# A change to a kernel

A Trainium2 kernel in raw Bass. Each change is traced through the code before it is run; then its result is given, and at the end why.

## The inputs

The reference program's inputs, by name, type and shape:

~~~text
L0_attn_hidden_states: float32 [1, 4096, 256]
L0_attn_Wq: float32 [256, 256]
L0_attn_bq: float32 [256]
L0_attn_Wk: float32 [256, 256]
L0_attn_bk: float32 [256]
L0_attn_Wv: float32 [256, 256]
L0_attn_bv: float32 [256]
L0_attn_Wo: float32 [256, 256]
L0_attn_bo: float32 [256]
L0_attn_rel_W: float32 [3, 512]
L0_attn_rel_b: float32 [3]
L0_attn_logical_bias: float32 [16, 3]
L0_attn_gate_W: float32 [16, 256]
L0_attn_gate_b: float32 [16]
L0_ffn_Wg: float32 [256, 8]
L0_ffn_W1: float32 [8, 256, 1024]
L0_ffn_b1: float32 [8, 1024]
L0_ffn_W2: float32 [8, 1024, 256]
L0_ffn_b2: float32 [8, 256]
~~~

## The kernel

This version passes the check below. Parts that the changes do not touch are left out, as marked.

~~~python
from contextlib import ExitStack
import concourse.bass as bass
from concourse import mybir
F32 = mybir.dt.float32
F16 = mybir.dt.float16
U32 = mybir.dt.uint32
I32 = mybir.dt.int32
ALU = mybir.AluOpType
ACT = mybir.ActivationFunctionType
AX = mybir.AxisListType
P = 128
S, D, H, HD = 4096, 256, 16, 16
NT = S // P
KC = D // P
PAIRS = H // 2
HH = H // 2
NB, BI = 8, 16
IS = P // 2
JU = 512
UNITS = S // JU
SPU = 2 * JU // P
STEPS = 2 * NT
VW = HD + 1
VPAD = H * VW + 15
E, F, TOP = 8, 1024, 2
FT = F // P
TB = 512
BT = TB // P
NBLK = (TOP * S - E) // TB + E
PAD = NT // 2
GT = 4
GROUPS = NT // GT
EPS = 1e-5
EXP_MAX = 43.0
M_ROW = 6 * BI
ROWS = M_ROW + BI
MXU = S // 512
PAIRN = PAIRS * MXU
MX_RING = 3
AHEAD = 16
START = 2 * (PAIRN + AHEAD)
OUT_AT = 1
M_UNIT = 6
R_AHEAD, D_AHEAD = 4, 3
CLAMP_SLOT, ACC_SLOT = 1, 0
UNROLL, LOOPS = 10, 3
C_MAPS = (12, 13)
def step_ring(jt, slot):
    return START + 4 * jt + 2 * slot + (1 if jt > OUT_AT else 0)
def step_bank(jt, slot):
    return step_ring(jt, slot) % MX_RING
OUT_RING = START + 4 * OUT_AT + 4
OUT_BANK = OUT_RING % MX_RING
def in_chunks(eng, chunk):
    with eng.Fori(0, LOOPS) as turn:
        for n in range(UNROLL):
            chunk(turn * UNROLL + n, n % 2, turn * (UNROLL // 2) + n // 2 + 1, False)
    for c in range(LOOPS * UNROLL, NT):
        chunk(c, c % 2, c // 2 + 1, c == NT - 1)
def by_block(tokens):
    return tokens.rearrange("o (t i b) d -> (o b) i t d", i=BI, b=NB)
def bank_owner(jobs, n, ring=8):
    if n < ring:
        return None
    eng = jobs[n - ring]
    return eng, sum(1 for e in jobs[:n - ring + 1] if e == eng)
def identity_into(nc, pool, t, zeroed, made):
    nc.gpsimd.memset(t, 0.0).then_inc(zeroed, 1)
    pool.wait_ge(zeroed, 1)
    nc.gpsimd.affine_select(out=t, in_=t, compare_op=ALU.not_equal, fill=1.0, base=0,
                            pattern=[[-1, P]], channel_multiplier=1).then_inc(made, 1)
def project_inputs(nc, kst, vp, hidden, wqT, bq, wkT, bk, wvT, bv, relT, rel_b, lbT, gwT, gate_b,
                   q_dram, c_dram, const_dram, dj_dram):
    with ExitStack() as ctx:
        def sb(name, shape, dt=F32):
            return ctx.enter_context(nc.sbuf_tensor("a_" + name, shape, dt))
        def sem(name):
            return ctx.enter_context(nc.semaphore("a_" + name))
        ps = ctx.enter_context(nc.psum_tensor("a_ps", [P, 8, 512], F32))
# ... lines 80 to 123 left out
        at = {job: n for n, job in enumerate(kinds)}
        qk_order = [j for k, j in kinds if k == "QK"]
        freed = {"act": act_job, "dve": dve_job}
        N_W = 14
        block = ctx.enter_context(nc.Block())
        def act_before(n):
            return sum(1 for e in jobs[:n] if e == "act")
        def dve_before(n):
            return sum(1 for e in jobs[:n] if e == "dve")
        def parts_of(m):
            return {2: own_room, 3: rooms[:, 0], 0: rooms[:, 1], 1: own_room}[m]
        @block.sync
        def _(sp):
# ... lines 137 to 157 left out
            for part, t in ((0, chi), (1, chi), (2, clo)):
                for k in range(2):
                    for b in range(NB):
                        sp.dma_start(c_dram[:, part, k].rearrange("x (i b) h -> b i x h", b=NB)[b],
                                     t[BI * b:BI * b + BI, k]).then_inc(stored, 16)
            for j in range(8):
                sp.wait_ge(act_job, act_before(at["DJ", j]) + 1)
# ... lines 165 to 167 left out
            for m in (2, 3):
                sp.wait_ge(k_filled[m], 16 * 32)
            sp.wait_ge(stored, 16 * (32 + 1 + 6 * NB))
        @block.gpsimd
        def _(pool):
            identity_into(nc, pool, ident[:, :], zeroed, ident_made)
            nc.gpsimd.memset(vp[:, :, 0:H * VW].rearrange("p t (h w) -> p t h w", w=VW)[:, :, :, HD:VW], 1.0).then_inc(ones_made, 1)
            nc.gpsimd.memset(vp[:, :, H * VW:VPAD], 0.0).then_inc(ones_made, 1)
        @block.vector
        def _(dve):
            chain = [0]
            def link(ins):
                chain[0] += 1
                ins.then_inc(dve_step, 1)
                dve.wait_ge(dve_step, chain[0])
            def normalise(q):
                dve.wait_ge(std_done, q + 1)
                link(nc.vector.reciprocal(rstd[:, 8 * q:8 * q + 8], std[:, 8 * q:8 * q + 8]))
                for t in range(8 * q, 8 * q + 8):
                    nc.vector.tensor_scalar(x[:, t], x[:, t], mv[:, t, 0:1], rstd[:, t:t + 1], ALU.subtract,
                                            ALU.mult).then_inc(xn_done, 1)
# ... lines 189 to 203 left out
            def coefficients():
# ... lines 205 to 208 left out
                nc.vector.tensor_tensor(consts[:, :, 4:4 + H], gate[:, :, :],
                                        mb[:, :].unsqueeze(1).broadcast_to([P, NT, H]), ALU.mult).then_inc(consts_done, 1)
                for k in range(2):
                    link(nc.vector.tensor_tensor(g[:, :, 0:H], gate[:, :, :],
                                                 lbd[:, k].unsqueeze(1).broadcast_to([P, NT, H]), ALU.mult))
                    link(nc.vector.tensor_copy(chi[:, k], g[:, :, 0:H]))
                    nc.vector.tensor_tensor(clo[:, k], g[:, :, 0:H], chi[:, k], ALU.subtract).then_inc(c_done, 1)
                    dve.wait_ge(c_done, k + 1)
            def job(n):
# ... lines 218 to 221 left out
                if kind == "QK":
                    m, tb = j // 8, j % 8
                    cols = slice(tb * 512, tb * 512 + 512)
                    dve.wait_ge(hi_done, qk_order.index(j) + 1)
                    if j == 8:
# ... lines 227 to 234 left out
                if kind == "V":
                    if j == 0:
                        dve.wait_ge(ones_made, 2)
                    dst = vp[:, 2 * j:2 * j + 2, 0:H * VW].rearrange("p t (h w) -> p t h w", w=VW)
                    for t in range(2):
                        ins = nc.vector.tensor_tensor(dst[:, t, :, 0:HD],
                                                      bank[:, t * D:t * D + D].rearrange("p (h w) -> p h w", w=HD),
                                                      bvb[:, :].rearrange("p (h w) -> p h w", w=HD), ALU.add)
                    ins.then_inc(dve_job, 1)
                if kind == "G":
                    w = NT // 2 * (H + 4)
                    nc.vector.tensor_tensor(g[:, j * 16:j * 16 + 16, :],
                                            bank[:, 0:w].rearrange("p (t n) -> p t n", n=H + 4),
                                            gb[:, :].unsqueeze(1).broadcast_to([P, 16, H + 4]), ALU.add).then_inc(dve_job, 1)
            done = 0
            for q in range(6):
                if q < 4:
                    dve.wait_ge(x_in[q], 16 * NB)
                    for t in range(8):
                        nc.vector.bn_stats(stats[:, t], x[:, 8 * q + t]).then_inc(dve_step, 1)
# ... lines 255 to 276 left out
        def _(act):
            for dst, src in ((wq[:, 1], wkT.rearrange("(c p) n -> p c n", p=P)),
# ... lines 279 to 290 left out
                             (bvb[:, :], bv.partition_broadcast(P))):
                act.dma_start(dst, src, allow_slow_non_contiguous=True).then_inc(w_in, 16)
            def deviations(q):
                act.wait_ge(var_done, q + 1)
                nc.scalar.activation(std[:, 8 * q:8 * q + 8], rstd[:, 8 * q:8 * q + 8], ACT.Sqrt).then_inc(std_done, 1)
# ... lines 296 to 336 left out
        def _(pe):
            pe.wait_ge(ident_made, 1)
            for n, (kind, j) in enumerate(kinds):
# ... lines 340 to 342 left out
                if kind == "T":
                    c, tb = j % 2, j // 2
                    pe.wait_ge(xn_done, 4 * tb + 4)
                    for t in range(4):
                        ins = pe.transpose(ps[:, n % 8, t * P:t * P + P], x[:, 4 * tb + t, c * P:c * P + P], ident[:, :])
                if kind == "QK":
                    m, tb = j // 8, j % 8
# ... lines 350 to 356 left out
                    for c in range(KC):
                        ins = pe.matmul(ps[:, n % 8, :], wq[:, m // 2, c, (m % 2) * P:(m % 2) * P + P],
                                        xnT[:, c, tb * 512:tb * 512 + 512], start=(c == 0), stop=(c == KC - 1))
                if kind == "G":
                    if j == 0:
                        pe.wait_ge(wts_done, 10)
                    for t in range(16):
                        tile = 16 * j + t
                        for c in range(KC):
                            ins = pe.matmul(ps[:, n % 8, t * (H + 4):(t + 1) * (H + 4)], xnT[:, c, tile * P:tile * P + P],
                                            gw[:, c, :], start=(c == 0), stop=(c == KC - 1))
                if kind == "DJ":
                    for c in range(KC):
                        ins = pe.matmul(ps[0:3, n % 8, :], wdj[:, c, :], xnT[:, c, j * 512:j * 512 + 512],
                                        start=(c == 0), stop=(c == KC - 1))
                if kind == "V":
                    for t in range(2):
                        tile = 2 * j + t
                        for c in range(KC):
                            ins = pe.matmul(ps[:, n % 8, t * D:t * D + D], xnT[:, c, tile * P:tile * P + P],
                                            wv[:, c, :], start=(c == 0), stop=(c == KC - 1))
                ins.then_inc(pe_job, 1)
def attend(nc, kst, vp, dj_dram, q_dram, c_dram, const_dram, m_dram, att_dram):
    with ExitStack() as ctx:
        def sb(name, shape, dt=F32):
            return ctx.enter_context(nc.sbuf_tensor("b_" + name, shape, dt))
        def sem(name):
            return ctx.enter_context(nc.semaphore("b_" + name))
        sc = ctx.enter_context(nc.psum_tensor("b_sc", [P, 2, 2, 512], F32))
        mx = ctx.enter_context(nc.psum_tensor("b_mx", [P, MX_RING, 512], F32))
        acc = ctx.enter_context(nc.psum_tensor("b_acc", [P, 4, P], F32))
        dj = sb("dj", [P, 2, 3, JU])
        rst = sb("rst", [ROWS, 2, NB, JU], F16)
        pr = sb("pr", [P, 2, 2, HH * P])
        qm = sb("qm", [P, 2, 2, PAIRS, P], F16)
        qx = sb("qx", [P, 2, PAIRS, P], F16)
        cm = sb("cm", [ROWS, 2, 2, NB, HH, BI], F16)
        cval = sb("cval", [ROWS, 2, NB, H], F16)
        eye = sb("eye", [ROWS, BI], F16)
        ident = sb("ident", [P, P])
        const = sb("const", [P, 2, H + 4])
# ... lines 398 to 407 left out
        names = ("zeroed", "ident_made", "eye_made", "q_zeroed", "ones_made", "att_zeroed",
                 "q_in", "qx_in0", "qx_in1", "m_out", "m_in", "dj_in0", "dj_in1", "const_in0", "const_in1", "cval_in0", "cval_in1", "c_made",
                 "scores_ready", "p_ready", "pv_done", "mx_ready", "mx_used", "m_step", "m_neg",
                 "d_ready", "e_ready", "sum_ready", "ln_ready", "r_ready", "hi_ready", "lo_ready",
                 "r_in0", "r_in1",
# ... lines 413 to 415 left out
        def waited(sp):
            sp.sem_inc(s["sp_waited"], 1)
        def parts_twice(x, ab, part):
            return q_dram[bass.ds(x, 1), ab, part].rearrange("o r q t -> o r (q t)").broadcast_to([2, BI, PAIRS * P])
        def sp_q(sp, x, par):
            for ab in range(2):
                for part in range(2):
                    row = 64 * ab + 32 * part
                    sp.dma_start(qm[row:row + 32, par, ab].rearrange("r q t -> r (q t)"),
                                 parts_twice(x, ab, part)).then_inc(s["q_in"], 16)
        def sp_qx(sp, x, par):
            for ab in range(2):
                for part in range(2):
                    row = 64 * ab + 32 * part
                    sp.dma_start(qx[row:row + 32, par].rearrange("r q t -> r (q t)"),
                                 parts_twice(x, ab, part)).then_inc(s[f"qx_in{par}"], 16)
        def sp_dj(sp, u):
            sp.dma_start(dj[:, u % 2], dj_dram[:, u * JU:u * JU + JU].partition_broadcast(P)).then_inc(s[f"dj_in{u % 2}"], 16)
        def sp_consts(sp, x, par):
            sp.dma_start(cval[0:M_ROW, par].rearrange("r b h -> r (b h)"),
                         c_dram[bass.ds(x, 1)].rearrange("o a k (i b) h -> (o a k i) (b h)", b=NB)).then_inc(s[f"cval_in{par}"], 16)
            sp.dma_start(const[:, par, 0:4],
                         const_dram[bass.ds(x, 1)].rearrange("o (b i) n -> (o i) b n", b=NB)[:, :, 0:4]).then_inc(s[f"const_in{par}"], 16)
            sp.dma_start(const[:, par, 4:4 + H],
                         const_dram[bass.ds(x, 1)].rearrange("o p n -> (o p) n")[:, 4:4 + H]).then_inc(s[f"const_in{par}"], 16)
        def sp_r(sp, x, u, k):
            sp.wait_ge(s["lo_ready"], 16 * x + 2 * u + k + 1)
            waited(sp)
            for part, t in enumerate((rhi, rlo, rhi)):
                row = 32 * part + BI * k
                sp.dma_start(rst[row:row + BI, u % 2], t[:, 2 * (u % 2) + k, :]).then_inc(s[f"r_in{u % 2}"], 16)
        def sp_att(sp, c):
            sp.wait_ge(s["att_made"], c + 1)
            waited(sp)
            sp.dma_start(att_dram[bass.ds(c, 1)].rearrange("o p n -> (o p) n"),
                         att[:, :, :].rearrange("p h w -> p (h w)")).then_inc(s["att_out"], 16)
        def sp_m_out(sp, x):
            sp.wait_ge(s["m_neg"], x + 1)
            waited(sp)
            sp.dma_start(m_dram[:, :], m16[:, :]).then_inc(s["m_out"], 16)
        def sp_m_in(sp, x, par):
            sp.wait_ge(s["m_out"], 16 * x + 16)
            waited(sp)
            sp.dma_start(cval[M_ROW:M_ROW + BI, par], m_dram.rearrange("(b i) h -> i b h", i=BI)).then_inc(s["m_in"], 16)
        @block.sync
        def _(sp):
# ... lines 462 to 470 left out
            sp.dma_start(att_dram[0], att[:, :, :].rearrange("p h w -> p (h w)")).then_inc(s["att_out"], 16)
            for u in range(2, 4):
                sp.wait_ge(s["d_ready"], 4 * (u - 1))
                sp_dj(sp, u)
            for k in range(2):
                sp_r(sp, 0, 0, k)
            sp_m_out(sp, 0)
            sp_m_in(sp, 0, 0)
            def chunk(c, par, nth, last):
                more = not last and not (isinstance(c, int) and c + 2 >= NT)
                for u in range(UNITS):
                    sp.wait_ge(s["scores_ready"], STEPS * c + max(SPU * u, 1))
                    waited(sp)
                    for k in range(2):
                        if u + 1 < UNITS:
                            sp_r(sp, c, u + 1, k)
                        elif not last:
                            sp_r(sp, c + 1, 0, k)
                    if u + 4 < UNITS or not last:
                        sp.wait_ge(s["d_ready"], 32 * c + 4 * u + 12)
                        waited(sp)
                        sp_dj(sp, (u + 4) % UNITS)
                    if u == 1:
                        sp_att(sp, c)
                    if u == 2 and not last:
                        sp_q(sp, c + 1, 1 - par)
                    if u == 3 and more:
                        sp.wait_ge(s["c_made"], 2 * c + 2)
                        waited(sp)
                        sp_qx(sp, c + 2, par)
                    if u == M_UNIT and not last:
                        sp_m_out(sp, c + 1)
                        sp_m_in(sp, c + 1, 1 - par)
                    if u + 1 == UNITS and more:
                        sp_consts(sp, c + 2, par)
            in_chunks(sp, chunk)
            sp_att(sp, NT)
            sp.wait_ge(s["att_out"], 16 * NT + 32)
        def pool_c(pool, x, par, nth, half):
            if half == 0:
                pool.wait_ge(s[f"cval_in{par}"], 16 * nth)
                pool.wait_ge(s["m_in"], 16 * (x + 1))
                if not (isinstance(x, int) and x < 2):
                    pool.wait_ge(s["scores_ready"], STEPS * (x - 1))
            nc.gpsimd.tensor_tensor(cm[:, par, half],
                                    cval[:, par, :, HH * half:HH * half + HH].unsqueeze(3).broadcast_to([ROWS, NB, HH, BI]),
                                    eye[:, :].unsqueeze(1).unsqueeze(1).broadcast_to([ROWS, NB, HH, BI]),
                                    ALU.mult).then_inc(s["c_made"], 1)
        def pool_r(pool, x, g):
            u, k = g // 2, g % 2
            n = 16 * x + g
            pool.wait_ge(s["e_ready"], 2 * n + 2)
            nc.gpsimd.tensor_tensor(ex[:, k, 0], ex[:, k, 0], ex[:, k, 1], ALU.add).then_inc(s["sum_ready"], 1)
            pool.wait_ge(s["r_ready"], n + 1)
            if not (isinstance(x, int) and x == 0 and u < 2):
                pool.wait_ge(s[f"r_in{u % 2}"], 96 * (UNITS // 2 * x + u // 2))
            pool.sem_inc(s["pool_waited"], 1)
            slot = 2 * (u % 2) + k
            nc.gpsimd.tensor_copy(rhi[:, slot], ex[:, k, 0]).then_inc(s["hi_ready"], 1)
            pool.wait_ge(s["hi_ready"], n + 1)
            nc.gpsimd.tensor_tensor(rlo[:, slot], ex[:, k, 0], rhi[:, slot], ALU.subtract).then_inc(s["lo_ready"], 1)
        @block.gpsimd
        def _(pool):
            identity_into(nc, pool, ident[:, :], s["zeroed"], s["ident_made"])
            nc.gpsimd.memset(qm[:, :, :, :, :], 0.0).then_inc(s["q_zeroed"], 1)
            nc.gpsimd.memset(att[:, :, :], 0.0).then_inc(s["att_zeroed"], 1)
            nc.gpsimd.memset(eye[:, :], 0.0).then_inc(s["eye_made"], 1)
            for n in range(ROWS // BI):
                pool.wait_ge(s["eye_made"], n + 1)
                nc.gpsimd.affine_select(out=eye[:, :], in_=eye[:, :], compare_op=ALU.not_equal, fill=1.0,
                                        base=-BI * n, pattern=[[-1, BI]], channel_multiplier=1).then_inc(s["eye_made"], 1)
            pool.wait_ge(s["eye_made"], ROWS // BI + 1)
            for g in range(R_AHEAD):
                pool_r(pool, 0, g)
            for half in range(2):
                pool_c(pool, 0, 0, 1, half)
            def chunk(c, par, nth, last):
                for turn in range(2 * UNITS):
                    g = turn + R_AHEAD
                    if g < 2 * UNITS:
                        pool_r(pool, c, g)
                    elif not last:
                        pool_r(pool, c + 1, g - 2 * UNITS)
                    if turn in C_MAPS and not last:
                        pool_c(pool, c + 1, 1 - par, nth + par, C_MAPS.index(turn))
            in_chunks(pool, chunk)
        def act_r_exp(act, x, n):
            g, k = 16 * x + n, n % 2
            act.wait_ge(s["d_ready"], 2 * g + 2)
            if not (isinstance(g, int) and g < 2):
                act.wait_ge(s["lo_ready"], g - 1)
            for i, sign in enumerate(((1.0, 1.0), (-1.0, 1.0))[k]):
                nc.scalar.activation(ex[:, k, i], dl[:, k, i], ACT.Exp, scale=sign).then_inc(s["e_ready"], 1)
        def act_r_inv(act, x, n):
            g, k = 16 * x + n, n % 2
            act.wait_ge(s["sum_ready"], g + 1)
            nc.scalar.activation(ex[:, k, 0], ex[:, k, 0], ACT.Ln, bias=1.0).then_inc(s["ln_ready"], 1)
            act.wait_ge(s["ln_ready"], g + 1)
            nc.scalar.activation(ex[:, k, 0], ex[:, k, 0], ACT.Exp, scale=-1.0).then_inc(s["r_ready"], 1)
        @block.scalar
        def _(act):
# ... lines 572 to 575 left out
            def chunk(c, par, nth, last):
                for jt in range(NT):
                    for half in range(2):
                        act.wait_ge(s["scores_ready"], STEPS * c + 2 * jt + half + 1)
                        nc.scalar.activation(pr[:, jt % 2, half, :], sc[:, half].rearrange("p a b -> p (a b)"),
                                             ACT.Exp).then_inc(s["p_ready"], 1)
                    g = jt // 2 + R_AHEAD
                    if g < 2 * UNITS:
                        (act_r_inv if jt % 2 else act_r_exp)(act, c, g)
                    elif not last:
                        (act_r_inv if jt % 2 else act_r_exp)(act, c + 1, g - 2 * UNITS)
            in_chunks(act, chunk)
        def dve_d(dve, x, par, nth, g, n):
# ... lines 589 to 593 left out
            done = 2 * (16 * x + g) + n
            if not (isinstance(done, int) and done < 4):
                dve.wait_ge(s["e_ready"], done - 3)
            d, b, limit, op = (((0, 0, EXP_MAX, ALU.min), (1, 1, EXP_MAX, ALU.min)),
# ... lines 598 to 600 left out
        def dve_pair(dve, x, n, bank):
            for ab in range(2):
                dve.wait_ge(s["mx_ready"], 2 * PAIRN * x + 2 * n + ab + 1)
                head, part = 2 * (n // MXU) + ab, n % MXU
                nc.vector.tensor_reduce(mxp[:, head, part:part + 1], mx[:, (bank + ab) % MX_RING, :], AX.X,
                                        ALU.max).then_inc(s["mx_used"], 1)
        def dve_m(dve, x, par, nth):
            dve.wait_ge(s["mx_used"], 2 * PAIRN * (x + 1))
            nc.vector.tensor_reduce(mrow[:, :], mxp[:, :, :], AX.X, ALU.max).then_inc(s["m_step"], 1)
            dve.wait_ge(s["m_step"], x + 1)
            if not (isinstance(x, int) and x == 0):
                dve.wait_ge(s["m_in"], 16 * x)
            nc.vector.scalar_tensor_tensor(out=m16[:, :], in0=mrow[:, :], scalar=-1.0, in1=const[:, par, 4:4 + H],
                                           op0=ALU.mult, op1=ALU.subtract).then_inc(s["m_neg"], 1)
        def dve_acc(dve, c):
            dve.wait_ge(s["pv_done"], NT * c + NT)
            dve.wait_ge(s["o_turned"], c + 1)
            nc.vector.tensor_copy(oT[:, :, :], acc[:, :, :]).then_inc(s["acc_read"], 1)
        def dve_out(dve, c):
            dve.wait_ge(s["o_turned"], c + 1)
            t = mx[:, OUT_BANK, :].rearrange("p (g w) -> p g w", w=32)
            nc.vector.reciprocal(rl[:, :], t[:, :, HD]).then_inc(s["att_step"], 1)
            dve.wait_ge(s["att_step"], c + 1)
            dve.wait_ge(s["att_out"], 16 * c + 16)
            nc.vector.tensor_tensor(att[:, :, :], t[:, :, 0:HD], rl[:, :].unsqueeze(2).broadcast_to([P, H, HD]),
                                    ALU.mult).then_inc(s["att_made"], 1)
        @block.vector
        def _(dve):
            nc.vector.memset(oT[:, :, :], 1.0).then_inc(s["acc_read"], 1)
            nc.vector.memset(rst[M_ROW:M_ROW + BI, :, :, :], 1.0).then_inc(s["ones_made"], 1)
            for n in range(PAIRN):
                if n % 2 == 0 and n < 2 * R_AHEAD:
                    for k in range(2):
                        dve_d(dve, 0, 0, 1, n // 2, k)
                dve_pair(dve, 0, n, 2 * n)
            dve_m(dve, 0, 0, 1)
            for n in range(AHEAD):
                dve_pair(dve, 1, n, 2 * PAIRN + 2 * n)
            for n in range(D_AHEAD):
                dve_d(dve, 0, 0, 1, R_AHEAD + n // 2, n % 2)
            def chunk(c, par, nth, last):
                more = not last and not (isinstance(c, int) and c + 2 >= NT)
                for jt in range(NT):
                    for slot in range(2):
                        n = 2 * jt + slot + AHEAD
                        if n < PAIRN and not last:
                            dve_pair(dve, c + 1, n, step_bank(jt, slot))
                        elif n >= PAIRN and more:
                            dve_pair(dve, c + 2, n - PAIRN, step_bank(jt, slot))
                        if slot == CLAMP_SLOT:
                            g, k = R_AHEAD + (jt + D_AHEAD) // 2, (jt + D_AHEAD) % 2
                            if g < 2 * UNITS:
                                dve_d(dve, c, par, nth, g, k)
                            elif not last:
                                dve_d(dve, c + 1, 1 - par, nth + par, g - 2 * UNITS, k)
                        if n + 1 == PAIRN and not last:
                            dve_m(dve, c + 1, 1 - par, nth + par)
                        if jt == NT - 1 and slot == ACC_SLOT:
                            dve_acc(dve, c)
                    if jt == OUT_AT:
                        dve_out(dve, c)
            in_chunks(dve, chunk)
            dve_out(dve, NT)
        def pe_scores(pe, c, par, jt, half):
            u, j0 = jt // 4, jt % 4 * P
            if jt == 0 and half == 0:
                pe.wait_ge(s["q_in"], 64 * c + 64)
            if not (isinstance(c, int) and c == 0 and jt == 0):
                pe.wait_ge(s["p_ready"], STEPS * c + 2 * jt + half - 1)
            for p in range(4):
                pair = 4 * half + p
                for side in range(2):
                    pe.matmul(sc[:, half, side, p * P:p * P + P], kst[:, pair, jt * P:jt * P + P],
                              qm[:, par, :, pair, side * IS:side * IS + IS], start=(p == 0), stop=False,
                              skip_group_check=True)
            if jt == 0:
                pe.wait_ge(s["c_made"], 2 * c + half + 1)
            if jt % 4 == 0 and half == 0:
                pe.wait_ge(s[f"r_in{u % 2}"], 96 * (UNITS // 2 * c + u // 2 + 1))
            for b in range(NB):
                side, i0 = b // (NB // 2), b % (NB // 2) * BI
                out = sc[:, half, side, :].rearrange("p (h i) -> p h i", h=HH)[:, :, i0:i0 + BI]
                ins = pe.matmul(out, rst[:, u % 2, b, j0:j0 + P], cm[:, par, half, b], start=False,
                                stop=(b % (NB // 2) == NB // 2 - 1), skip_group_check=True)
            ins.then_inc(s["scores_ready"], 1)
        def pe_pair(pe, x, par, nth, n, bank):
            pair, j0 = n // MXU, n % MXU * 512
            if n == 0:
                pe.wait_ge(s[f"qx_in{par}"], 64 * nth)
            for ab in range(2):
                rows = slice(64 * ab, 64 * ab + 64)
                pe.matmul(mx[:, (bank + ab) % MX_RING, :], qx[rows, par, pair, :], kst[rows, pair, j0:j0 + 512],
                          start=True, stop=True).then_inc(s["mx_ready"], 1)
        def pe_step_pair(pe, c, par, nth, jt, slot, last, more):
            n = 2 * jt + slot + AHEAD
            if n < PAIRN and not last or n >= PAIRN and more:
                unit = 2 * PAIRN * c + START + 4 * jt + 2 * slot
                since = step_ring(jt, slot) - OUT_RING
                pe.wait_ge(s["mx_used"], unit if since == 1 else unit - 1)
                if since == 3:
                    pe.wait_ge(s["att_made"], c + 1)
            if n < PAIRN and not last:
                pe_pair(pe, c + 1, 1 - par, nth + par, n, step_bank(jt, slot))
            elif n >= PAIRN and more:
                pe_pair(pe, c + 2, par, nth + 1, n - PAIRN, step_bank(jt, slot))
        def pe_pv(pe, c, jt):
            if jt == 0:
                pe.wait_ge(s["acc_read"], c + 1)
            for half in range(2):
                pe.wait_ge(s["p_ready"], STEPS * c + 2 * jt + half + 1)
                for k in range(HH):
                    h = HH * half + k
                    ins = pe.matmul(acc[32 * (h % 4):32 * (h % 4) + 32, h // 4, :], vp[:, jt, VW * h:VW * h + 32],
                                    pr[:, jt % 2, half].rearrange("p (a h i) -> p h a i", a=2, h=HH)[:, k],
                                    start=(jt == 0 and half == 0 and k < 4), stop=(jt == NT - 1), skip_group_check=True)
            ins.then_inc(s["pv_done"], 1)
        def pe_out(pe, c, used):
            pe.wait_ge(s["mx_used"], used)
            pe.wait_ge(s["acc_read"], c + 1)
            for g in range(4):
                ins = pe.transpose(mx[:, OUT_BANK, g * P:g * P + P], oT[:, g, :], ident[:, :])
            ins.then_inc(s["o_turned"], 1)
        @block.tensor
        def _(pe):
            pe.wait_ge(s["ident_made"], 1)
            for x, count in ((0, PAIRN), (1, AHEAD)):
                for n in range(count):
                    if 2 * PAIRN * x + 2 * n >= MX_RING - 1:
                        pe.wait_ge(s["mx_used"], 2 * PAIRN * x + 2 * n - 1)
                    pe_pair(pe, x, x, 1, n, 2 * PAIRN * x + 2 * n)
            pe.wait_ge(s["ones_made"], 1)
            for half in range(2):
                pe_scores(pe, 0, 0, 0, half)
            def chunk(c, par, nth, last):
                more = not last and not (isinstance(c, int) and c + 2 >= NT)
                for jt in range(NT):
                    if jt < NT - 1:
                        for half in range(2):
                            pe_scores(pe, c, par, jt + 1, half)
                    elif not last:
                        for half in range(2):
                            pe_scores(pe, c + 1, 1 - par, 0, half)
                    pe_step_pair(pe, c, par, nth, jt, 0, last, more)
                    pe_pv(pe, c, jt)
                    pe_step_pair(pe, c, par, nth, jt, 1, last, more)
                    if jt == OUT_AT:
                        pe_out(pe, c, 2 * PAIRN * NT if last else 2 * PAIRN * c + START + 4 * jt + 2)
            in_chunks(pe, chunk)
            pe_out(pe, NT, 2 * PAIRN * NT)
def experts(nc, hidden, woT, bo, wg, w1, b1, w2, b2, att_dram, xs_dram, ys_dram, out):
    with ExitStack() as ctx:
        def sb(name, shape, dt=F32):
            return ctx.enter_context(nc.sbuf_tensor("c_" + name, shape, dt))
        def sem(name):
            return ctx.enter_context(nc.semaphore("c_" + name))
        ps = ctx.enter_context(nc.psum_tensor("c_ps", [P, 8, 512], F32))
        x1 = sb("x1", [P, NT, D])
        a_room = sb("a", [P, NT * D])
        a = a_room[:, :].rearrange("p (t d) -> p t d", t=NT)
        hT = a_room[:, :].bitcast(F16).rearrange("p (o v f t) -> p o v f t", o=2, v=2, f=FT)
        aT_room = sb("aT", [P, KC * S])
        aT = aT_room[:, :].rearrange("p (c s) -> p c s", c=KC)
        picked = (aT_room[:, :].rearrange("p (t d) -> p t d", t=NT), a)
        wo = sb("wo", [P, KC, D])
        wgs = sb("wgs", [P, KC, E])
        bob = sb("bob", [P, D])
        ident = sb("ident", [P, P])
        earlier = sb("earlier", [P, P])
        ones = sb("ones", [P, P])
        zeros = sb("zeros", [P, D])
        stats = sb("stats", [P, NT, 6])
        mv = sb("mv", [P, NT, 2])
        std = sb("std", [P, NT])
        rstd = sb("rstd", [P, NT])
        lg = sb("lg", [P, NT, E])
        top = sb("top", [P, NT, 8])
        topi = sb("topi", [P, NT, 8], U32)
        topf = sb("topf", [P, NT, TOP])
        iota_i = sb("iota_i", [P, NBLK], I32)
        iota_f = sb("iota_f", [P, NBLK])
        diff = sb("diff", [P, NT])
        e_diff = sb("e_diff", [P, NT])
        pw = sb("pw", [P, TOP, NT])
        chosen = sb("chosen", [P, TOP, NT, E])
        mask = sb("mask", [P, NT, E])
        upto = [sb(f"upto{n}", [P, PAD + NT, E]) for n in range(2)]
        steps8 = sb("steps8", [P, 8])
# ... lines 788 to 817 left out
        for par in range(2):
# ... lines 819 to 827 left out
        def before(eng, n):
            return sum(1 for e in jobs[:n] if e == eng)
        N_W = 3
        block = ctx.enter_context(nc.Block())
        def fetch_x(sp, b):
            if b >= 2:
                sp.wait_ge(s["x_turned"], KC * (b - 1))
            sp.dma_start(xb[:, b % 2].rearrange("p t d -> p (t d)"),
                         xs_dram[b * TB:b * TB + TB].rearrange("(p t) d -> p (t d)", t=BT)).then_inc(s[f"x_in{b % 2}"], 16)
        def fetch_first(sp, b):
            par = b % 2
            e = sp.value_load(blk_e[0:1, b:b + 1], min_val=0, max_val=E - 1)
            if b >= 1:
                sp.wait_ge(s["w1_lo"], b)
            if b >= 4:
                sp.wait_ge(s["relu_done"], FT * (b - 3))
            sp.dma_start(w1r[:, :].rearrange("p (c f) -> p c f", c=KC),
                         w1[bass.ds(e, 1)].rearrange("o (c p) f -> p (o c) f", p=P)).then_inc(s[f"w1_in{par}"], 16)
            sp.dma_start(b1b[:, b % 4], b1[bass.ds(e, 1)].rearrange("o (p f) -> (o p) f", f=FT)).then_inc(s[f"w1_in{par}"], 16)
        def fetch_second(sp, b):
            par = b % 2
            e = sp.value_load(blk_e[0:1, b:b + 1], min_val=0, max_val=E - 1)
            if b >= 1:
                sp.wait_ge(s["w2_lo"], b)
            if b >= 4:
                sp.wait_ge(s["y_done"], BT * (b - 3))
            sp.dma_start(w2r[:, :], w2[bass.ds(e, 1)].rearrange("o (p f) d -> (o p) (f d)", f=FT)).then_inc(s[f"w2_in{par}"], 16)
            sp.dma_start(b2b[:, b % 4], b2[bass.ds(e, 1)].broadcast_to([P, D])).then_inc(s[f"w2_in{par}"], 16)
        def store(sp, b):
            sp.wait_ge(s["y_done"], BT * (b + 1))
            sp.dma_start(ys_dram[b * TB:b * TB + TB].rearrange("(p t) d -> p (t d)", t=BT),
                         y[:, b % 2].rearrange("p t d -> p (t d)")).then_inc(s[f"y_out{b % 2}"], 16)
        @block.sync
        def _(sp):
# ... lines 862 to 865 left out
            for q in range(4):
                t = slice(8 * q, 8 * q + 8)
                sp.dma_start(a[:, t, :], att_dram.rearrange("t p d -> p t d")[:, t, :]).then_inc(s[f"a_in{q}"], 16)
                for b in range(NB):
                    sp.dma_start(x1[BI * b:BI * b + BI, t, :], by_block(hidden)[b, :, t, :]).then_inc(s[f"h_in{q}"], 16)
            sp.wait_ge(s["zeroed"], 1)
            for b in range(NBLK):
                sp.dma_start(xs_dram[b * TB:b * TB + TB].rearrange("(p t) d -> p t d", t=BT),
                             zeros[:, :].unsqueeze(1).broadcast_to([P, BT, D])).then_inc(s["zero_out"], 16)
            sp.wait_ge(s["blk_made"], 1)
            fetch_first(sp, 0)
# ... lines 877 to 887 left out
            for g in range(GROUPS):
                t = slice(g * GT, g * GT + GT)
                sp.wait_ge(s["added"], TOP * GT * (g + 1))
                for b in range(NB):
                    sp.dma_start(by_block(out)[b, :, t, :], x1[BI * b:BI * b + BI, t, :]).then_inc(s["stored"], 16)
            sp.wait_ge(s["stored"], 16 * NB * GROUPS)
        def split_lo(eng, unit, b, raw, parts, hi, lo):
            eng.wait_ge(s[hi], b + 1)
            unit.tensor_tensor(parts[:, b % 2, 1].rearrange("p a b -> p (a b)"), raw[:, :],
                                    parts[:, b % 2, 0].rearrange("p a b -> p (a b)"), ALU.subtract).then_inc(s[lo], 1)
        @block.gpsimd
        def _(pool):
# ... lines 900 to 912 left out
            for t in range(0, NT, 4):
                if t % 8 == 0:
                    pool.wait_ge(s[f"h_in{t // 8}"], 16 * NB)
                nc.gpsimd.tensor_tensor(x1[:, t:t + 4, :], x1[:, t:t + 4, :],
                                        bob[:, :].unsqueeze(1).broadcast_to([P, 4, D]), ALU.add).then_inc(s["bias_added"], 1)
            pool.wait_ge(s["pos_made"], 1)
            pool.wait_ge(s["xn_done"], NT)
# ... lines 920 to 940 left out
        def choose(dve, link):
# ... lines 942 to 950 left out
            link(nc.vector.tensor_copy(topf[:, :, :], topi[:, :, 0:TOP]))
            experts_b = iota_f[:, 0:E].unsqueeze(1).broadcast_to([P, NT, E])
            for r in range(TOP):
                ins = nc.vector.tensor_tensor(chosen[:, r], experts_b, topf[:, :, r:r + 1].broadcast_to([P, NT, E]), ALU.is_equal)
                link(ins)
            nc.vector.tensor_tensor(mask[:, :, :], chosen[:, 0], chosen[:, 1], ALU.add).then_inc(s["mask_made"], 1)
            dve.wait_ge(s["exp_done"], 1)
# ... lines 958 to 960 left out
            link(nc.vector.tensor_scalar(steps8[:, :], iota_f[:, 0:8], float(TB), None, ALU.mult))
            link(nc.vector.tensor_tensor(below[:, :, :], iota_f[:, 0:E].unsqueeze(2).broadcast_to([P, E, E]),
                                         iota_f[:, 0:E].unsqueeze(1).broadcast_to([P, E, E]), ALU.is_gt))
            dve.wait_ge(s["ranks_done"], 1)
            within = ps[:, 0, 0:NT * E].rearrange("p (t e) -> p t e", e=E)
# ... lines 966 to 972 left out
            summed = upto[src]
            link(nc.vector.tensor_tensor(cmp[:, :, :], summed[:, PAD + NT - 1, :].unsqueeze(2).broadcast_to([P, E, 8]),
                                         steps8[:, :].unsqueeze(1).broadcast_to([P, E, 8]), ALU.is_gt))
            link(nc.vector.tensor_reduce(nblk[:, :], cmp[:, :, :], AX.X, ALU.add))
            link(nc.vector.tensor_tensor(below[:, :, :], below[:, :, :],
                                         nblk[:, :].unsqueeze(1).broadcast_to([P, E, E]), ALU.mult))
            link(nc.vector.tensor_reduce(first_blk[:, :], below[:, :, :], AX.X, ALU.add))
            link(nc.vector.tensor_tensor(slot[:, :, :], summed[:, PAD - 1:PAD + NT - 1, :], within, ALU.add))
            link(nc.vector.scalar_tensor_tensor(out=slot[:, :, :], in0=first_blk[:, :].unsqueeze(1).broadcast_to([P, NT, E]),
                                                scalar=float(TB), in1=slot[:, :, :], op0=ALU.mult, op1=ALU.add))
            for r in range(TOP):
# ... lines 984 to 986 left out
            nc.vector.tensor_copy(pos[:, :, :], pos_f[:, :, :]).then_inc(s["pos_made"], 1)
            link(nc.vector.tensor_tensor(blk_cmp[:, :, :], iota_f[0:1, :].unsqueeze(2).broadcast_to([1, NBLK, E]),
                                         first_blk[0:1, :].unsqueeze(1).broadcast_to([1, NBLK, E]), ALU.is_ge))
            link(nc.vector.tensor_reduce(blk_f[:, :], blk_cmp[:, :, :], AX.X, ALU.add))
            link(nc.vector.tensor_scalar(blk_f[:, :], blk_f[:, :], -1.0, None, ALU.add))
            nc.vector.tensor_copy(blk_e[:, :], blk_f[:, :]).then_inc(s["blk_made"], 1)
        def split_x(dve, b):
            for c in range(KC):
                dve.wait_ge(s["x_hi"], KC * b + c + 1)
                nc.vector.tensor_tensor(xT[:, b % 2, 1, c], ps[:, 6 + c, :], xT[:, b % 2, 0, c],
                                        ALU.subtract).then_inc(s["x_lo"], 1)
        def split_h(dve, b, f):
            n = b * FT + f
            dve.wait_ge(s["relu_done"], n + 1)
            nc.vector.tensor_copy(hT[:, b % 2, 0, f], h32[:, n % 2]).then_inc(s["h_split"], 1)
            dve.wait_ge(s["h_split"], 2 * n + 1)
            nc.vector.tensor_tensor(hT[:, b % 2, 1, f], h32[:, n % 2], hT[:, b % 2, 0, f],
                                    ALU.subtract).then_inc(s["h_split"], 1)
        def add_bias(dve, b, t):
            par, nth = b % 2, b // 2
            if t == 0:
                dve.wait_ge(s[f"w2_in{par}"], 32 * nth + 32)
                if nth:
                    dve.wait_ge(s[f"y_out{par}"], 16 * nth)
            d = BT * b + t
            dve.wait_ge(s["down_done"], d + 1)
            nc.vector.tensor_tensor(y[:, par, t], ps[:, 4 + d % 2, 0:D], b2b[:, b % 4], ALU.add).then_inc(s["y_done"], 1)
        @block.vector
        def _(dve):
            chain = [0]
            def link(ins):
                chain[0] += 1
                ins.then_inc(s["dve_step"], 1)
                dve.wait_ge(s["dve_step"], chain[0])
            def layer_stats(j):
                for t in (2 * j, 2 * j + 1):
                    nc.vector.bn_stats(stats[:, t], x1[:, t]).then_inc(s["dve_step"], 1)
                    chain[0] += 1
# ... lines 1025 to 1078 left out
        def split_hi(act, b, raw, parts, arrived, hi):
            act.wait_ge(s[f"{arrived}{b % 2}"], 32 * (b // 2) + 32)
            nc.scalar.copy(parts[:, b % 2, 0].rearrange("p a b -> p (a b)"), raw[:, :]).then_inc(s[hi], 1)
        def take_x(act, b):
            if b >= 2:
                act.wait_ge(s["up_done"], FT * (b - 1))
            for c in range(KC):
                act.wait_ge(s["x_turned"], KC * b + c + 1)
                nc.scalar.copy(xT[:, b % 2, 0, c], ps[:, 6 + c, :]).then_inc(s["x_hi"], 1)
# ... lines 1088 to 1119 left out
        def turn_x(pe, b):
            pe.wait_ge(s[f"x_in{b % 2}"], 16 * (b // 2) + 16)
            if b >= 1:
                pe.wait_ge(s["x_lo"], KC * b)
            for c in range(KC):
                for t in range(BT):
                    ins = pe.transpose(ps[:, 6 + c, t * P:t * P + P], xb[:, b % 2, t, c * P:c * P + P], ident[:, :])
                ins.then_inc(s["x_turned"], 1)
        parts = ((0, 0), (1, 0), (0, 1))
        def up(pe, b, f):
            n = b * FT + f
            if n >= 4:
                pe.wait_ge(s["relu_done"], n - 3)
            for c in range(KC):
                for wp, xp in parts:
                    ins = pe.matmul(ps[:, n % 4, :], w1p[:, b % 2, wp, c, f:F:FT], xT[:, b % 2, xp, c],
                                    start=(c == 0 and wp == 0 and xp == 0), stop=(c == KC - 1 and xp == 1))
            ins.then_inc(s["up_done"], 1)
        def down(pe, b, t):
            d = BT * b + t
            if d >= 2:
                pe.wait_ge(s["y_done"], d - 1)
            for f in range(FT):
                for hp, wp in parts:
                    ins = pe.matmul(ps[:, 4 + d % 2, 0:D], hT[:, b % 2, hp, f, t * P:t * P + P],
                                    w2p[:, b % 2, wp, f, :], start=(f == 0 and hp == 0 and wp == 0),
                                    stop=(f == FT - 1 and wp == 1))
            ins.then_inc(s["down_done"], 1)
        @block.tensor
        def _(pe):
            pe.wait_ge(s["w_in"], 16 * N_W)
            pe.wait_ge(s["ident_made"], 1)
            for n, (kind, j) in enumerate(kinds):
# ... lines 1153 to 1172 left out
                if kind == "G":
                    for t in range(NT):
                        for c in range(KC):
                            ins = pe.matmul(ps[:, n % 8, t * E:t * E + E], aT[:, c, t * P:t * P + P], wgs[:, c, :],
                                            start=(c == 0), stop=(c == KC - 1))
                ins.then_inc(s["pe_job"], 1)
            pe.wait_ge(s["dve_job"], before("dve", len(kinds)))
            pe.wait_ge(s["act_job"], before("act", len(kinds)))
# ... lines 1181 to 1183 left out
            pe.matmul(ps[:, 0, 0:NT * E], earlier[:, :], flat, start=True, stop=True)
            pe.matmul(ps[:, 1, 0:NT * E], ones[:, :], flat, start=True, stop=True).then_inc(s["ranks_done"], 1)
            turn_x(pe, 0)
            pe.wait_ge(s["pos_made"], 1)
# ... lines 1188 to 1202 left out
def preln_attention_moe_kernel(nc, hidden, wqT, bq, wkT, bk, wvT, bv, woT, bo, relT, rel_b, lbT, gwT, gate_b,
                               wg, w1, b1, w2, b2, out):
    with ExitStack() as ctx:
        def dram(name, shape, dt=F32):
            return nc.dram_tensor(name, shape, dt, kind="Internal").ap()
# ... lines 1208 to 1213 left out
        with ExitStack() as attention:
            kst = attention.enter_context(nc.sbuf_tensor("kst", [P, PAIRS, S], F16))
            vp = attention.enter_context(nc.sbuf_tensor("vp", [P, NT, VPAD], F32))
# ... lines 1217 to 1222 left out
_INS = [("L0_attn_hidden_states", False), ("L0_attn_Wq", True), ("L0_attn_bq", False), ("L0_attn_Wk", True),
# ... lines 1224 to 1227 left out
def kernel(**inputs):
# ... lines 1229 to 1234 left out
    for name, turned in _INS:
# ... lines 1236 to 1238 left out
        args.append(nc.dram_tensor(f"in_{name}_dram", a.shape, _mybir.dt.from_np(a.dtype), kind="ExternalInput").ap())
    args.append(nc.dram_tensor("out_0_dram", (1, S, D), _mybir.dt.float32, kind="ExternalOutput").ap())
# ... lines 1241 to 1244 left out
~~~

## The check

Each version is built for the chip and then run in the instruction-level simulator with its race detector on. The run must end, and the outputs must be finite and agree with the reference within bounds. A version can fail by a data race, a semaphore race, a deadlock, NaN or inf, wrong values, a read of memory that it has not written, or a refusal by the build. The simulator fills memory that was never written with NaN and refuses most reads of bytes that still belong to an earlier tile.

## Change 1, to the kernel above

~~~diff
--- before.py
+++ after.py
@@ -513,7 +513,7 @@
                 if not (isinstance(x, int) and x < 2):
                     pool.wait_ge(s["scores_ready"], STEPS * (x - 1))
             nc.gpsimd.tensor_tensor(cm[:, par, half],
-                                    cval[:, par, :, HH * half:HH * half + HH].unsqueeze(3).broadcast_to([ROWS, NB, HH, BI]),
+                                    cval[:, par, :, half:H:2].unsqueeze(3).broadcast_to([ROWS, NB, HH, BI]),
                                     eye[:, :].unsqueeze(1).unsqueeze(1).broadcast_to([ROWS, NB, HH, BI]),
                                     ALU.mult).then_inc(s["c_made"], 1)
         def pool_r(pool, x, g):
@@ -661,28 +661,35 @@
                         dve_out(dve, c)
             in_chunks(dve, chunk)
             dve_out(dve, NT)
-        def pe_scores(pe, c, par, jt, half):
+        def pe_relation(pe, c, par, jt, half):
             u, j0 = jt // 4, jt % 4 * P
-            if jt == 0 and half == 0:
-                pe.wait_ge(s["q_in"], 64 * c + 64)
-            if not (isinstance(c, int) and c == 0 and jt == 0):
-                pe.wait_ge(s["p_ready"], STEPS * c + 2 * jt + half - 1)
-            for p in range(4):
-                pair = 4 * half + p
-                for side in range(2):
-                    pe.matmul(sc[:, half, side, p * P:p * P + P], kst[:, pair, jt * P:jt * P + P],
-                              qm[:, par, :, pair, side * IS:side * IS + IS], start=(p == 0), stop=False,
-                              skip_group_check=True)
             if jt == 0:
                 pe.wait_ge(s["c_made"], 2 * c + half + 1)
             if jt % 4 == 0 and half == 0:
                 pe.wait_ge(s[f"r_in{u % 2}"], 96 * (UNITS // 2 * c + u // 2 + 1))
+            if not (isinstance(c, int) and c == 0 and jt == 0):
+                pe.wait_ge(s["p_ready"], STEPS * c + 2 * jt + half - 1)
             for b in range(NB):
                 side, i0 = b // (NB // 2), b % (NB // 2) * BI
                 out = sc[:, half, side, :].rearrange("p (h i) -> p h i", h=HH)[:, :, i0:i0 + BI]
-                ins = pe.matmul(out, rst[:, u % 2, b, j0:j0 + P], cm[:, par, half, b], start=False,
-                                stop=(b % (NB // 2) == NB // 2 - 1), skip_group_check=True)
-            ins.then_inc(s["scores_ready"], 1)
+                pe.matmul(out, rst[:, u % 2, b, j0:j0 + P], cm[:, par, half, b], start=(i0 == 0), stop=False,
+                          skip_group_check=True)
+        def pe_products(pe, c, par, jt):
+            if jt == 0:
+                pe.wait_ge(s["q_in"], 64 * c + 64)
+            for pair in range(PAIRS):
+                for side in range(2):
+                    for ab in range(2):
+                        rows = slice(64 * ab, 64 * ab + 64)
+                        ins = pe.matmul(sc[:, ab, side, pair * IS:pair * IS + IS], kst[rows, pair, jt * P:jt * P + P],
+                                        qm[rows, par, ab, pair, side * IS:side * IS + IS], start=False,
+                                        stop=(pair == PAIRS - 1), skip_group_check=True)
+                        if pair == PAIRS - 1 and side == 1:
+                            ins.then_inc(s["scores_ready"], 1)
+        def pe_scores(pe, c, par, jt):
+            for half in range(2):
+                pe_relation(pe, c, par, jt, half)
+            pe_products(pe, c, par, jt)
         def pe_pair(pe, x, par, nth, n, bank):
             pair, j0 = n // MXU, n % MXU * 512
             if n == 0:
@@ -706,13 +713,11 @@
         def pe_pv(pe, c, jt):
             if jt == 0:
                 pe.wait_ge(s["acc_read"], c + 1)
-            for half in range(2):
-                pe.wait_ge(s["p_ready"], STEPS * c + 2 * jt + half + 1)
-                for k in range(HH):
-                    h = HH * half + k
-                    ins = pe.matmul(acc[32 * (h % 4):32 * (h % 4) + 32, h // 4, :], vp[:, jt, VW * h:VW * h + 32],
-                                    pr[:, jt % 2, half].rearrange("p (a h i) -> p h a i", a=2, h=HH)[:, k],
-                                    start=(jt == 0 and half == 0 and k < 4), stop=(jt == NT - 1), skip_group_check=True)
+            pe.wait_ge(s["p_ready"], STEPS * c + 2 * jt + 2)
+            for h in range(H):
+                ins = pe.matmul(acc[32 * (h % 4):32 * (h % 4) + 32, h // 4, :], vp[:, jt, VW * h:VW * h + 32],
+                                pr[:, jt % 2, h % 2].rearrange("p (a h i) -> p h a i", a=2, h=HH)[:, h // 2],
+                                start=(jt == 0 and h < 4), stop=(jt == NT - 1), skip_group_check=True)
             ins.then_inc(s["pv_done"], 1)
         def pe_out(pe, c, used):
             pe.wait_ge(s["mx_used"], used)
@@ -729,17 +734,14 @@
                         pe.wait_ge(s["mx_used"], 2 * PAIRN * x + 2 * n - 1)
                     pe_pair(pe, x, x, 1, n, 2 * PAIRN * x + 2 * n)
             pe.wait_ge(s["ones_made"], 1)
-            for half in range(2):
-                pe_scores(pe, 0, 0, 0, half)
+            pe_scores(pe, 0, 0, 0)
             def chunk(c, par, nth, last):
                 more = not last and not (isinstance(c, int) and c + 2 >= NT)
                 for jt in range(NT):
                     if jt < NT - 1:
-                        for half in range(2):
-                            pe_scores(pe, c, par, jt + 1, half)
+                        pe_scores(pe, c, par, jt + 1)
                     elif not last:
-                        for half in range(2):
-                            pe_scores(pe, c + 1, 1 - par, 0, half)
+                        pe_scores(pe, c + 1, 1 - par, 0)
                     pe_step_pair(pe, c, par, nth, jt, 0, last, more)
                     pe_pv(pe, c, jt)
                     pe_step_pair(pe, c, par, nth, jt, 1, last, more)
~~~

### Trace

Step 1. The diff, hunk by hunk.
- `pool_c`: the head slice of `cval` becomes `half:H:2`; it feeds `cm[:, par, half]`.
- `pe_scores` splits into `pe_relation` (K=ROWS matmuls, now first and now carrying `start`) and `pe_products` (64-row matmuls on `kst`/`qm`, now accumulating). It touches `sc`'s four banks and the waits on `c_made`, `r_in`, `p_ready` and `q_in`, plus the increments of `scores_ready`.
- `pe_pv`: one `p_ready` wait, and `pr` indexed by `h % 2`, `h // 2`; it writes `acc`.
- The tensor block: three call sites lose their `half` loops.

Step 2. Head mapping in `cm`. `half:H:2` with H=16 gives 0,2,..,14 for half 0 and 1,3,..,15 for half 1. Both have 8 entries, so `[ROWS, NB, 8]` unsqueezed to `[ROWS, NB, 8, 16]` fits `cm[:, par, half]`. Slot h of half holds head 2h+half. The products write `sc[:, ab, side, pair * IS:...]`, which is slot `pair` of half `ab`. Is that head 2*pair+ab? `dve_pair` names its maxima `2 * (n // MXU) + ab` for the same `kst[rows]`, so the numbering agrees. The M row comes through the same `cval` slice, so the subtracted maximum follows the same head.

Step 3. Product operands. `kst[rows, pair, jt*P..]` is [64,128], `qm[rows, par, ab, pair, side*64..]` is [64,64], and the output is [128,64]. Are rows 64*ab..+63 of `qm[.., ab]` filled? `sp_q` writes `row = 64 * ab + 32 * part` for parts 0 and 1 into `qm[row:row + 32, par, ab]`, exactly those rows. The old K=128 form multiplied the other 64 rows by the memset zeros, so dropping them leaves the sums unchanged. Both operands start at partition 0 or 64, both legal row positions in the Trainium skill (TensorE: Matmul & The Clock Gate).

Step 4. PSUM start flags. Each `sc[:, half, side]` is 512 fp32, one bank: bank 2*half+side. For half 0, b=0 has side 0, i0=0 and `start=True`; b=1,2,3 have i0=16,32,48 and start False; b=4 restarts on side 1. The strided output `[:, :, i0:i0+16]` names 8*16=128 columns. The question is whether the other 384 columns accumulate onto the previous step. The Trainium skill (PSUM) says `first_mm` clears the bits of the whole bank over the written quadrants, and a strided output sets bits only on the columns it addresses. M is 128, so all quadrants are cleared, and b=1..3 overwrite. After four matmuls all 512 columns are written. Products then add with `start=False` once per column: pair 0..7 times 64 covers 512. No stale sum remains.

Step 5. Row tiles and banks. ab=0 products use the upper 64 rows and only banks 0 and 1; ab=1 uses the lower 64 and only banks 2 and 3. The order for one pair is bank 0, 2, 1, 3. Can two different row tiles meet in one bank? Among products, never. The preceding relation matmul takes 112 rows, so it occupies both halves of the array; a following 64-row product shares row groups with it and comes behind it. The last relation target is bank 3, and the first product that writes bank 3 is three matmuls later. No overlap of row tiles appears.

Step 6. `scores_ready` count and meaning. The increment is placed under `pair == PAIRS - 1 and side == 1`, which holds for ab=0 and then ab=1: two per step, as STEPS = 64 per chunk requires. At the first increment, are banks 0 and 1 finished? Pair 7 goes side 0 ab 0, side 0 ab 1, side 1 ab 0 (increment), side 1 ab 1 (increment). All ab=0 matmuls are at or before the first increment, and matmuls complete in program order, per the Trainium skill's TensorE page. The ACT half 0 read touches banks 0 and 1 while PE finishes bank 3, a different bank.

Step 7. Overwrite of `sc`. `pe_relation` waits `p_ready >= 64c + 2jt + half - 1` before its first matmul. For c=0, jt=1: half 0 waits 1, half 1 waits 2. For c=5, jt=16: 351 and 352, the reads of step 15's halves. At jt=0, c=1: 63 and 64, the last step of chunk 0. The products follow both waits on PE. ACT still reading banks 2,3 while half 0 relation writes 0,1 is a different-bank case.

Step 8. `pr` and pv. ACT writes `pr[:, jt % 2, half, :]` as (side, 8, 64); head h now reads half h%2, slot h//2, agreeing with Step 2. The wait `64c + 2jt + 2` covers both halves before h=0. Reuse: scores(jt) is issued in iteration jt-1, behind pv(jt-2), so its `scores_ready` implies that the read of the same `pr` slot is done. In `acc`, h=0..3 at jt=0 start four different quadrants of the one bank; h=4..15 follow with cleared bits at other columns. The set and order of h are those of the output layout, so `dve_out` still sees head h at group h.

Step 9. Deadlock through the earlier `c_made` wait. The first `scores_ready` of a chunk now needs both maps. Does the second map need that first increment? For c+1, half 1 is made at pool turn 13, after `pool_r(c+1, 1)`. That needs `e_ready` and `r_ready` from ACT at jt=26 and 27 of chunk c, and `r_in0 >= 96*4*(c+1)`, whose last part is unit 6 of chunk c, sent when SP is at u=5. `m_in` follows `dve_m` at jt=23, slot 1, and SP's u=6 needs 64c+48. `scores_ready >= 64*(x-1)` with x=c+1 is 64c. All precede PE's iteration jt=31, where the wait stands. At startup, `pool_c(0, ..)` skips `scores_ready` for both halves, and its `m_in` comes from `sp_m_in(sp, 0, 0)` before SP's loop. No cycle. ACT's lines 572 to 575 and part of `dve_d` are left out and untouched.

Step 10. Both `p_ready` values of jt are now awaited before any score of jt+1. ACT's half 1 of jt needs only the second increment of step jt, already issued by PE. The r-work between ACT steps comes after that activation, so the chain advances.

Step 11. Buffers freed by `scores_ready`. SP at unit u waits `64c + 8u`, or 64c+1 at u=0, before replacing `rst[(u+1) % 2]`. Unit u-1's last relation is in jt=4u-1, whose two increments make 64c+8u; at u=0 the count passes 64c, the whole previous chunk. Relation reads now come before every increment of their step, so the guarantee is at least as strong. `qm[1-par]` is refilled at u=2 behind 64c+16, past chunk c-1's last products. `cm[par]` for x waits 64(x-1), the end of chunk x-2.

Step 12. `q_in >= 64c+64` at jt=0 now stands in `pe_products`, ahead of the first `qm` read; the relation does not read `qm`. The `r_in` and `c_made` waits precede the `rst` and `cm` reads. Rows 96..111 of `rst` rest on `ones_made`, awaited before the first `pe_scores`.

Step 13. Forecast. No fault was found. The riskiest access is the ACT read of banks 0 and 1 on the first of two increments while products still run; it is closed by the ab order inside `if pair == PAIRS - 1 and side == 1` and in-order matmul completion. The accumulation order in fp32 changes only rounding. The version is expected to pass.

Verdict before the run: it passes the check (chance of passing: 90 in 100).

### Result

The version passed the check. It also gave the right result on a Trainium2 chip.

## Why change 1 passed

A near version failed with a data race:

~~~text
PsumBankConflict: PSUM bank conflict (core 0): PE WRITE(b_sc) and the earlier PE WRITE(b_sc) both use PSUM bank 1, partitions 0-31, and nothing orders them: the earlier instruction is PE instruction #434 and engine PE is only synchronized with PE instructions through #429. PSUM collision: two Tensor Engine matmuls from different row tiles (stationary operands at SBUF partitions 64 and 0, tiling mode 64x128) write the same PSUM bank quadrant (partitions 0-127 and 0-127) without ordering. The PE array runs different row tiles of one tiling mode concurrently; on trn2 this is NRT error 1004 (PSUM_COLLISION) at 4 or more fp32 columns per matmul and silently wrong sums at 1-2 columns.
[cut]
~~~

From that version to this one (the hunks that bear on the fault; 2 others are left out):

~~~diff
--- before.py
+++ after.py
@@ -662,17 +662,4 @@
             in_chunks(dve, chunk)
             dve_out(dve, NT)
-        def pe_products(pe, c, par, jt, half):
-            if jt == 0 and half == 0:
-                pe.wait_ge(s["q_in"], 64 * c + 64)
-            if not (isinstance(c, int) and c == 0 and jt == 0):
-                pe.wait_ge(s["p_ready"], STEPS * c + 2 * jt + half - 1)
-            for p in range(4):
-                pair = 4 * half + p
-                for turn in range(2):
-                    for ab in range(2):
-                        side, rows = (turn + ab) % 2, slice(64 * ab, 64 * ab + 64)
-                        pe.matmul(sc[:, half, side, p * P + ab * IS:p * P + ab * IS + IS],
-                                  kst[rows, pair, jt * P:jt * P + P], qm[rows, par, ab, pair, side * IS:side * IS + IS],
-                                  start=(p == 0 and turn == 0), stop=False, skip_group_check=True)
         def pe_relation(pe, c, par, jt, half):
             u, j0 = jt // 4, jt % 4 * P
@@ -681,15 +668,27 @@
             if jt % 4 == 0 and half == 0:
                 pe.wait_ge(s[f"r_in{u % 2}"], 96 * (UNITS // 2 * c + u // 2 + 1))
+            if not (isinstance(c, int) and c == 0 and jt == 0):
+                pe.wait_ge(s["p_ready"], STEPS * c + 2 * jt + half - 1)
             for b in range(NB):
                 side, i0 = b // (NB // 2), b % (NB // 2) * BI
                 out = sc[:, half, side, :].rearrange("p (h i) -> p h i", h=HH)[:, :, i0:i0 + BI]
-                ins = pe.matmul(out, rst[:, u % 2, b, j0:j0 + P], cm[:, par, half, b], start=False,
-                                stop=(b % (NB // 2) == NB // 2 - 1), skip_group_check=True)
-            ins.then_inc(s["scores_ready"], 1)
+                pe.matmul(out, rst[:, u % 2, b, j0:j0 + P], cm[:, par, half, b], start=(i0 == 0), stop=False,
+                          skip_group_check=True)
+        def pe_products(pe, c, par, jt):
+            if jt == 0:
+                pe.wait_ge(s["q_in"], 64 * c + 64)
+            for pair in range(PAIRS):
+                for side in range(2):
+                    for ab in range(2):
+                        rows = slice(64 * ab, 64 * ab + 64)
+                        ins = pe.matmul(sc[:, ab, side, pair * IS:pair * IS + IS], kst[rows, pair, jt * P:jt * P + P],
+                                        qm[rows, par, ab, pair, side * IS:side * IS + IS], start=False,
+                                        stop=(pair == PAIRS - 1), skip_group_check=True)
+                        if pair == PAIRS - 1 and side == 1:
+                            ins.then_inc(s["scores_ready"], 1)
         def pe_scores(pe, c, par, jt):
             for half in range(2):
-                pe_products(pe, c, par, jt, half)
-            for half in range(2):
                 pe_relation(pe, c, par, jt, half)
+            pe_products(pe, c, par, jt)
         def pe_pair(pe, x, par, nth, n, bank):
             pair, j0 = n // MXU, n % MXU * 512
~~~

The easiest place to break was the bank that each 64-row product writes. In `pe_products` the output is `sc[:, ab, side, ...]` with `rows = slice(64 * ab, 64 * ab + 64)`. Row tile 0 therefore writes only banks 0 and 1, and row tile 64 only banks 2 and 3. No bank receives products from both.

The near version wrote `sc[:, half, side, ...]` with `side, rows = (turn + ab) % 2, slice(64 * ab, 64 * ab + 64)`. For half 0, bank 1 got rows 64 at turn 0, ab 1, and then rows 0 at turn 1, ab 0, the very next matmul. The message names bank 1, stationary operands at partitions 64 and 0, mode 64x128, and nothing ordering them. That adjacent pair is likely the one reported. The deciding rule is in the message and on the Trainium skill's PSUM page: different row tiles of one tiling mode must not write one bank × quadrant unordered.

Starting the bank also moved. The relation matmuls now carry `start=(i0 == 0)`, four of them cover the 512 columns, and every product adds with `start=False`. The original avoided the hazard with 128-row products, which have no row tiles.

The trace in hindsight. The forecast was right. Step 5 decided it: the bank is chosen by `ab`, so row tiles never share a bank.
Step 5 is false in "the first product that writes bank 3 is three matmuls later": with the order 0, 2, 1, 3 it is the fourth matmul after the last relation matmul, three standing between. Its conclusion stands.
Step 10 is false in "Both `p_ready` values of jt are now awaited before any score of jt+1": half 0's eight relation matmuls wait only for 64c + 2jt + 1. The wait for 64c + 2jt + 2 comes before half 1's relation, so before every product.
The result settles the doubts about 112-row matmuls next to 64-row ones and about the earlier `c_made` wait. Step 9's `e_ready` and `r_ready` totals do lean on unseen lines: the printed `chunk` of ACT starts at group `R_AHEAD`, so the first four groups must come from lines 572 to 575, which the step names as left out.

To carry over. When K=128 matmuls are split into 64-row tiles, list for each PSUM bank which row tiles write it, and check that the output index ties each bank to one row tile or that the writes of different row tiles to it are ordered. Also check that the matmul that clears the bank now comes first.
